# A change to a kernel

A Trainium2 kernel in raw Bass. Each change is traced through the code before it is run; then its result is given, and at the end why.

## The inputs

From the reference program:

~~~python
kernel_name = 'mk_adj_preln_d2_adj_r2_81eb5b'
_drawn_inputs = setup_inputs
def setup_inputs(seed: int=0):
    np.random.seed(seed)
    _w = jnp.asarray
    def _rec_inputs():
        import jax
        import jax.numpy as jnp
        _gk = jax.random.key(seed)
        x = -0.0005207 + 1.001 * jax.random.normal(jax.random.fold_in(_gk, 1), (8192, 128), jnp.float32)
        _w = (1.0 + jnp.arange(8192, dtype=jnp.float32)) ** (-0.5)
        _w = _w / _w.mean()
        _pij = jnp.clip(0.000488281 * _w[:, None] * _w[None, :], 0.0, 1.0)
        _a = jax.random.uniform(jax.random.fold_in(_gk, 2), (8192, 8192)) < _pij
        adj = _a.astype(jnp.int32)
        return (x, adj)
    x, adj = _rec_inputs()
    def _L0_gnn_setup():
        import jax, jax.numpy as jnp
        import numpy as np
        N = 4096
        D_IN = 128
        D_OUT = 128
        NEG_INF = -9000000000000000.0
        key = jax.random.key(seed)
        k1, k2, k3, k4 = jax.random.split(key, 4)
        node_features = jax.random.normal(k1, (N, D_IN), dtype=jnp.float32)
        adjacency_matrix = jax.random.randint(k2, (N, N), 0, 2, dtype=jnp.int32)
        W = jax.random.normal(k3, (D_OUT, D_IN), dtype=jnp.float32) / np.sqrt(D_IN)
        b_W = jnp.zeros((D_OUT,), dtype=jnp.float32)
        a_vec = jax.random.normal(k4, (2 * D_OUT,), dtype=jnp.float32) / np.sqrt(2 * D_OUT)
        b_a = jnp.zeros((1,), dtype=jnp.float32)
        return {'node_features': node_features, 'adjacency_matrix': adjacency_matrix, 'W': W, 'b_W': b_W, 'a_vec': a_vec, 'b_a': b_a}
    _L0_gnn_all = _L0_gnn_setup()
    _L0_gnn_in = {k: v for k, v in _L0_gnn_all.items() if k in ('W', 'b_W', 'a_vec', 'b_a')}
    del _L0_gnn_all
    def _L1_gnn_setup():
        import jax, jax.numpy as jnp
        import numpy as np
        N, F_IN, F_OUT = (4096, 128, 128)
        ALPHA = 0.2
        NEG = -9000000000000000.0
        key = jax.random.key(seed)
        k1, k2, k3, k4, k5 = jax.random.split(key, 5)
        h = jax.random.normal(k1, (N, F_IN), dtype=jnp.float32)
        adj = jax.random.randint(k2, (N, N), 0, 2, dtype=jnp.int32)
        W_w = jax.random.normal(k3, (F_IN, F_OUT), dtype=jnp.float32) / np.sqrt(F_IN)
        W_b = jax.random.normal(k4, (F_OUT,), dtype=jnp.float32) * 0.01
        a = jax.random.normal(k5, (2 * F_OUT, 1), dtype=jnp.float32) / np.sqrt(2 * F_OUT)
        return {'h': h, 'adj': adj, 'W_w': W_w, 'W_b': W_b, 'a': a}
    _L1_gnn_all = _L1_gnn_setup()
    _L1_gnn_in = {k: v for k, v in _L1_gnn_all.items() if k in ('W_w', 'W_b', 'a')}
    del _L1_gnn_all
    return {'x': x, 'adj': adj, 'L0_gnn_W': _L0_gnn_in['W'], 'L0_gnn_b_W': _L0_gnn_in['b_W'], 'L0_gnn_a_vec': _L0_gnn_in['a_vec'], 'L0_gnn_b_a': _L0_gnn_in['b_a'], 'L1_gnn_W_w': _L1_gnn_in['W_w'], 'L1_gnn_W_b': _L1_gnn_in['W_b'], 'L1_gnn_a': _L1_gnn_in['a']}
def setup_inputs(seed=0):
    import zlib
    import numpy as np
    out = dict(_drawn_inputs(seed))
    spreads = {'L0_gnn_b_W': (0.0, 0.1)}
    factors = {'L1_gnn_W_b': 6.954}
    for name, (base, spread) in spreads.items():
        noise = np.random.default_rng([zlib.crc32(name.encode()), seed]).standard_normal(out[name].shape)
        drawn = base * np.exp(spread * noise) if base else spread * noise
        out[name] = jnp.asarray(drawn.astype(out[name].dtype))
    for name, factor in factors.items():
        out[name] = (out[name] * factor).astype(out[name].dtype)
    return out
~~~

## The kernel

This version passes the check below. Parts that the changes do not touch are left out, as marked.

~~~python
import concourse.bass as bass
from concourse import mybir
from contextlib import ExitStack
import math
NODES = 8192
DIM = 128
LAYERS = 2
EPS = 1e-5
TILE = 128
TILES = NODES // TILE
ONE, POS_T, NEG_S = DIM, DIM + 1, DIM + 2
EXT = DIM + 3
# ... lines 13 to 18 left out
WORDS = NODES // PLANES
BANK = 512
QUARTERS = 4
QCOLS = NODES // QUARTERS
# ... lines 23 to 33 left out
X_GROUPS = TILES // X_GROUP
NODE_ROUNDS = 7
class EdgeList:
    def __init__(self, ident, tile, part, parts, cap, groups, chunks, base):
# ... lines 38 to 43 stand in the diff
        parts = 8 if t == 0 else 2 if t < 4 else 1
        cap = 48 if t == 0 else 32 if t < 8 else 24 if t < 20 else 16
        groups = 0 if t == 0 else 16 if t < 8 else 8
        mean = EDGES_PER_ROW * NODES * (math.sqrt(t + 1) - math.sqrt(t)) / math.sqrt(TILES) / parts
        chunks = math.ceil((mean + MARGIN * math.sqrt(mean)) / TILE)
        for part in range(parts):
            lists.append(EdgeList(len(lists), t, part, parts, cap, groups, chunks, base))
# ... lines 51 to 56 stand in the diff
MAX_PICKS = max(e.cap * e.chunks for e in LISTS)
class Unit:
    def __init__(self, tile, lists, first, last):
        self.tile, self.lists, self.first, self.last = tile, lists, first, last
def plan_rounds():
    heavy, light = list(range(12)), list(range(12, TILES))
    order = light[-10:]
    rest = light[:-10]
    for i in range(12):
        order += [heavy[i]] + rest[3 * i:3 * i + 3]
    order += rest[36:]
    extract = {}
    for k, t in enumerate(order):
        if t:
            extract.setdefault(k + 1, []).extend(OF_TILE[t])
        else:
            for v, e in enumerate(OF_TILE[0]):
                extract.setdefault(k + 3 + 4 * v, []).append(e)
    n = 0
    for k in sorted(extract):
        extract[k].sort(key=lambda e: e.tile == 0)
        for e in extract[k]:
            e.order, e.round = n, k
            n += 1
    units = []
    for t in range(TILES):
        if t == 0:
            units += [Unit(0, [e], i == 0, i == len(OF_TILE[0]) - 1) for i, e in enumerate(OF_TILE[0])]
        else:
            units.append(Unit(t, OF_TILE[t], True, True))
    waiting = sorted(units, key=lambda u: u.lists[-1].order)
    sums, k, budget = {}, NODE_ROUNDS + 1, 0
# ... lines 89 to 95 stand in the diff
                break
            if k < TILES and budget < min(size, 14):
                break
            budget -= size
            lists += len(u.lists)
            sums.setdefault(k, []).append(waiting.pop(0))
        k += 1
    return order, extract, units, sums, k
ORDER, EXTRACT, UNITS, SUMS, ROUNDS = plan_rounds()
TURN_0 = ORDER.index(0)
SUM_ORDER = [[u for k in range(ROUNDS) for u in SUMS.get(k, [])], UNITS]
FIRST_UNIT = [0, len(UNITS)]
U_OF = [{id(u): n for n, u in enumerate(us)} for us in SUM_ORDER]
FINISHED = [[u.tile for u in us if u.last] for us in SUM_ORDER]
F_OF = [{t: n for n, t in enumerate(ts)} for ts in FINISHED]
G_OF = []
for _us in SUM_ORDER:
    _n = len(G_OF) * len(LISTS)
    G_OF.append({e.id: _n + i for i, e in enumerate(e for u in _us for e in u.lists)})
GATHERED, SUMMED, _done, _slots = [{}, {}], [{}, {}], 0, [0] * LIST_SLOTS
for _l, _us in enumerate(SUM_ORDER):
    for _u in _us:
        for _e in _u.lists:
            _done += _e.chunks
            _slots[G_OF[_l][_e.id] % LIST_SLOTS] += _e.chunks
            SUMMED[_l][_e.id] = _done
            GATHERED[_l][_e.id] = _slots[G_OF[_l][_e.id] % LIST_SLOTS]
IN_ORDER = [[e for u in us for e in u.lists] for us in SUM_ORDER]
BY_G = IN_ORDER[0] + IN_ORDER[1]
KEPT = [sum(not e.groups and e.order <= n for e in LISTS) for n in range(len(LISTS))]
PARTIAL_OF = [{id(u): sum(not (v.first and v.last) for v in SUM_ORDER[l][:n]) + l * len(OF_TILE[0])
# ... lines 127 to 133 stand in the diff
    st_dram = [nc.dram_tensor(f"t_and_neg_s_{l}", (2, NODES), F32, kind="Internal").ap() for l in range(LAYERS)]
    x1_dram = nc.dram_tensor("x_after_layer_0", (NODES, DIM), F32, kind="Internal").ap()
    with ExitStack() as ctx:
        def sb(name, shape, dt):
            return ctx.enter_context(nc.sbuf_tensor(name, shape, dt))
# ... lines 139 to 142 left out
        adj_sb = sb("adj_sb", [128, ADJ_SLOTS, HCOLS], I32)
        sign_bytes, gathered_bytes = 2 * NODES, LIST_SLOTS * MAX_CHUNKS * TABLE * 4
        work = sb("work", [128, sign_bytes + gathered_bytes], FP8)
        sign = work[:, 0:sign_bytes].rearrange("p (s c) -> p s c", s=2)
        gathered = work[:, sign_bytes:sign_bytes + gathered_bytes].bitcast(F32).rearrange("p (s c d) -> p s c d", s=LIST_SLOTS, d=TABLE)
        member = sb("member", [128, CHUNKS * TILE], FP8)
# ... lines 149 to 152 left out
        found = sb("found", [128, 2, MAX_CAP], F32)
        found_i = sb("found_i", [128, 2, MAX_CAP], I32)
        word_i = sb("word_i", [128, 2, MAX_CAP], I32)
        bits = sb("bits", [128, 2, MAX_CAP * PLANES], I32)
        column = sb("column", [128, 2, MAX_CAP * PLANES], F32)
# ... lines 158 to 164 stand in the diff
        rank = sb("rank", [128, 2, MAX_CHUNKS], F32)
        at_rank = sb("at_rank", [128, 2, MAX_PICKS], F32)
        chosen_sum = sb("chosen_sum", [128, 2, MAX_CHUNKS], F32)
        source = sb("source", [128, CHUNKS], I32)
        row_of = sb("row_of", [128, CHUNKS], F32)
        degree = sb("degree", [128, len(LISTS)], F32)
        tile_degree = sb("tile_degree", [128, 2, 1], F32)
        true_degree = sb("true_degree", [128, QUARTERS * TILES], F32)
        overfull = sb("overfull", [128, len(LISTS)], F32)
# ... lines 174 to 196 left out
        ident_h = sb("ident_h", [128, PLANES, 128], F16)
        averager = sb("averager", [128, 128], F32)
        minus_half = sb("minus_half", [128, 1], F32)
        before = sb("before", [128, 2, 128], F32)
        count_h = sb("count_h", [128, MAX_CHUNKS * TILE], F16)
        word_part = sb("word_part", [128, WORDS], F16)
        bit_word = sb("bit_word", [128, PLANES], I32)
        plane_col = sb("plane_col", [128, PLANES], F32)
        count_s = sb("count_s", [128, MAX_CAP], F32)
# ... lines 206 to 220 left out
        degrees = sb("degrees", [128, 2], F32)
# ... lines 222 to 224 left out
        use_general = sb("use_general", [128, 1], I32)
# ... lines 226 to 234 left out
        cast_done, pack_done, words_kept = sem("cast_done"), sem("pack_done"), sem("words_kept")
        tops_done, degree_known, offset_ready, split_ready, member_ready, list_turned, list_ready = \
            sem("tops_done"), sem("degree_known"), sem("offset_ready"), sem("split_ready"), sem("member_ready"), \
            sem("list_turned"), sem("list_ready")
# ... lines 239 to 245 left out
        s_spread, z_done, leaky_done, prob_done, lone_done, weighted, chunk_summed = \
            sem("s_spread"), sem("z_done"), sem("leaky_done"), sem("prob_done"), sem("lone_done"), sem("weighted"), sem("chunk_summed")
# ... lines 248 to 255 left out
        units_in = [SUMS, {k: [u] for k, u in enumerate(UNITS)}]
        def tiles_of(units):
            return [u.tile for u in units if u.last]
        def lists_of(units):
            return [e for u in units for e in u.lists]
        def finish_index(l, t):
            return TILES * l + F_OF[l][t]
        def node_index(l, t):
            return t if l == 0 else TILES + F_OF[0][t]
# ... lines 265 to 274 left out
        def store_x_new(eng, l, t):
            n = finish_index(l, t)
            eng.wait_ge(x_done, n + 1)
            eng.dma_start(x_dst[l][t * TILE:(t + 1) * TILE, :], x_new[:, n % 4, :]).then_inc(x_stored[n % 4], 16)
        def store_table(eng, l, t):
            m = node_index(l, t)
# ... lines 281 to 288 left out
        def _(sp):
# ... lines 290 to 300 left out
            for k, t in enumerate(ORDER):
                for h in range(HALVES):
                    n = HALVES * k + h
                    if n >= ADJ_SLOTS:
                        sp.wait_ge(cast_done, QUARTERS // HALVES * (n - ADJ_SLOTS + 1))
# ... lines 306 to 316 left out
        def _(pool):
# ... lines 318 to 357 left out
            def node_sums(l, t):
# ... lines 359 to 365 left out
                else:
                    pool.wait_ge(summed_h, m)
                    pool.tensor_tensor(h_sum[:], h_sum[:], ext[:, m % EXT_SLOTS, 0:DIM], ALU.add).then_inc(summed_h, 1)
                pool.tensor_copy(nat_v[:, :, t:t + 1], ext[:, m % EXT_SLOTS, POS_T:NEG_S + 1].rearrange("p (c o) -> p c o", o=1)) \
                    .then_inc(st_kept, 1)
            def gather(l, e):
                g = G_OF[l][e.id]
                pool.wait_ge(list_ready, e.order + 1)
                if g >= LIST_SLOTS:
                    pool.wait_ge(chunk_summed, SUMMED[(g - LIST_SLOTS) // len(LISTS)][BY_G[g - LIST_SLOTS].id])
# ... lines 376 to 379 left out
            for k in range(ROUNDS + 1):
# ... lines 381 to 390 left out
                for t in tiles_of(SUMS.get(k - 1, [])):
                    power(node_index(1, t))
                for e in lists_of(SUMS.get(k + 1, [])):
                    gather(0, e)
            for t in tiles_of(SUMS.get(ROUNDS - 1, [])):
# ... lines 396 to 400 left out
        def _(pe):
# ... lines 402 to 413 left out
            def pack(k, q):
                pe.wait_ge(cast_done, QUARTERS * k + q + 1)
                if q == 0:
                    if k:
                        before_it = ORDER[k - 1]
                        if before_it:
                            pe.wait_ge(tops_done, max(e.order for e in OF_TILE[before_it]) + 1 - KEPT[max(e.order for e in OF_TILE[before_it])])
# ... lines 421 to 425 left out
                for b in range(PLANES // QUARTERS * q, PLANES // QUARTERS * (q + 1)):
                    for h in range(2):
                        first = WORDS * b + BANK * h
                        mm = pe.matmul(packed[:, BANK * h:BANK * (h + 1)], ident_h[:, b, :], sign[:, k % 2, first:first + BANK],
                                       start=False, stop=(b == PLANES - 1), skip_group_check=True)
                mm.then_inc(pack_done, 1)
            def offsets(e):
                pe.wait_ge(degree_known, e.order + 1)
                if e.order:
                    pe.wait_ge(list_ready, e.order)
                pe.matmul(ps_list[:, 0:1], before[:, 0, :], degree[:, e.id:e.id + 1], start=True, stop=True)
                pe.matmul(ps_list[:, 1:2], before[:, 1, :], degree[:, e.id:e.id + 1], start=True, stop=True).then_inc(offset_ready, 1)
            def turn_list(e):
                pe.wait_ge(split_ready, e.order + 1)
                pe.wait_ge(member_ready, e.order + 1)
                width, p = SEL_C + e.cap, e.order % 2
# ... lines 442 to 447 left out
                mm.then_inc(list_turned, 1)
            def spread_s(l, units):
                lists = lists_of(units)
                if not lists:
                    return
                first = G_OF[l][lists[0].id]
                pe.wait_ge(s_ready, l + 1)
                if first:
                    pe.wait_ge(z_done, first)
                for e in lists:
                    g = G_OF[l][e.id]
                    for c in range(e.chunks):
                        col = MAX_CHUNKS * (g % LIST_SLOTS) + c
                        for part in range(3):
                            mm = pe.matmul(ps_s[:, col:col + 1], member[:, TILE * (e.base + c):TILE * (e.base + c + 1)],
                                           s_parts[:, e.tile, part:part + 1], start=(part == 0), stop=(part == 2), skip_group_check=True)
                    mm.then_inc(s_spread, 1)
            def wait_bank(n):
                l = n // len(UNITS)
                u = SUM_ORDER[l][n % len(UNITS)]
                if u.first and u.last:
                    pe.wait_ge(x_done, finish_index(l, u.tile) + 1)
                else:
                    pe.wait_ge(part_done, PARTIAL_OF[l][id(u)] + 1)
            def sum_unit(l, u):
                n = FIRST_UNIT[l] + U_OF[l][id(u)]
                if n >= 2:
                    wait_bank(n - 2)
                to = acc[n % 2][:, 0:DIM + 1]
                if u.last:
                    pe.wait_ge(lone_done, finish_index(l, u.tile) + 1)
                    pe.wait_ge(mean_kept, l + 1)
                    pe.matmul(to, lone[:, finish_index(l, u.tile) % 2, :], mean_row[:], start=True, stop=False, skip_group_check=True)
                for e in u.lists:
                    g = G_OF[l][e.id]
                    pe.wait_ge(rows_gathered[g % LIST_SLOTS], 16 * GATHERED[l][e.id])
                    for c in range(e.chunks):
                        w = SUMMED[l][e.id] - e.chunks + c
                        pe.wait_ge(weighted, w + 1)
                        pe.matmul(to, weights[:, w % WEIGHT_SLOTS, :], gathered[:, g % LIST_SLOTS, c, 0:DIM + 1],
                                  start=(not u.last and e is u.lists[0] and c == 0), stop=(e is u.lists[-1] and c == e.chunks - 1),
                                  skip_group_check=True).then_inc(chunk_summed, 1)
# ... lines 490 to 505 left out
            for k in range(ROUNDS + 1):
                units, fresh = SUMS.get(k, []), [node_index(1, t) for t in tiles_of(SUMS.get(k - 1, []))]
                lists = EXTRACT.get(k, [])
                if k < NODE_ROUNDS:
# ... lines 510 to 512 left out
                    for q in range(QUARTERS):
                        for m in ms[len(ms) * q // QUARTERS:len(ms) * (q + 1) // QUARTERS]:
# ... lines 515 to 518 left out
                    for e in lists:
                        offsets(e)
                        turn_list(e)
                    continue
                if k == NODE_ROUNDS:
# ... lines 524 to 541 stand in the diff
                        turn(m)
# ... lines 543 to 548 stand in the diff
            close_nodes(1)
            pe.wait_ge(broken_known, 1)
            pe.wait_ge(mean_kept, 2)
            pe.matmul(ps_t[:, 0:n_flags], averager[:], broken[:], start=True, stop=True).then_inc(broken_counted, 1)
            spread_s(1, UNITS[:1])
            for i, u in enumerate(UNITS):
                spread_s(1, UNITS[i + 1:i + 2])
                sum_unit(1, u)
        @block.scalar
        def _(act):
            def cast(k, q):
                n = HALVES * k + q // 2
                act.wait_ge(adj_loaded[n % ADJ_SLOTS], 16 * (n // ADJ_SLOTS + 1))
                if k >= 2:
                    act.wait_ge(pack_done, QUARTERS * (k - 2) + q + 1)
                t, part = ORDER[k], q % 2
                nc.scalar.activation(sign[:, k % 2, QCOLS * q:QCOLS * (q + 1)], adj_sb[:, n % ADJ_SLOTS, QCOLS * part:QCOLS * (part + 1)],
                                     ACT.Relu, saturate=False, accum_out=true_degree[:, QUARTERS * t + q:QUARTERS * t + q + 1]).then_inc(cast_done, 1)
            def keep_words():
                act.wait_ge(pack_done, QUARTERS * (TURN_0 + 1))
                nc.scalar.copy(words_0[:], packed[:]).then_inc(words_kept, 1)
            def copy_turned(m):
                act.wait_ge(turned, m + 1)
                if m >= 2:
                    act.wait_ge(projected, m - 1)
                nc.scalar.copy(centred_t[:, m % 2, :], ps_t[:, 0:DIM]).then_inc(copied, 1)
# ... lines 575 to 578 left out
            def exp(l, e):
                g = G_OF[l][e.id]
                act.wait_ge(leaky_done, g + 1)
                if g >= LIST_SLOTS:
                    act.wait_ge(weighted, SUMMED[(g - LIST_SLOTS) // len(LISTS)][BY_G[g - LIST_SLOTS].id])
                nc.scalar.activation(prob[:, g % LIST_SLOTS, 0:e.chunks], leaky[:, g % LIST_SLOTS, 0:e.chunks], ACT.Exp).then_inc(prob_done, 1)
            def node_0(m):
                if m == 0:
                    copy_turned(0)
                if m + 1 < TILES:
                    copy_turned(m + 1)
                    if (m + 1) % X_GROUP == X_GROUP - 1 and (m + 1) // X_GROUP + X_SLOTS < X_GROUPS:
# ... lines 591 to 596 stand in the diff
                    ms = NODES_OF_ROUND[k]
# ... lines 598 to 627 stand in the diff
                exp(1, e)
        @block.vector
        def _(dve):
            steps = [0]
            def step(ins):
                steps[0] += 1
                ins.then_inc(dve_steps, 1)
                return steps[0]
            def settle(n=None):
                dve.wait_ge(dve_steps, steps[0] if n is None else n)
# ... lines 638 to 651 left out
            def node_centre(m):
# ... lines 653 to 659 left out
                nc.vector.tensor_scalar(var_eps[:, m % 2, :], mean_var[:, m % 2, 1:2], EPS, None, ALU.add).then_inc(var_done, 1)
            def node_ext(m):
# ... lines 662 to 667 left out
                nc.vector.scalar_tensor_tensor(out=ext[:, m % EXT_SLOTS, :], in0=ps_h[:, 0:EXT], scalar=rstd[:, m % 2, 0:1],
                                               in1=bias[m // TILES][:], op0=ALU.mult, op1=ALU.add).then_inc(ext_done, 1)
# ... lines 670 to 677 left out
            for l in range(LAYERS):
# ... lines 679 to 683 left out
                step(nc.vector.tensor_scalar(b_wide[l][:], ident[:], 0.0, b_raw[l][:, 0:1], ALU.mult, ALU.add))
            settle()
# ... lines 686 to 695 left out
            settle()
            for l in range(LAYERS):
                step(nc.vector.tensor_scalar(bias[l][:, ONE:ONE + 1], bias[l][:, ONE:ONE + 1], 1.0, None, ALU.add))
            nc.vector.tensor_tensor(bias[0][:, NEG_S:NEG_S + 1], bias[0][:, NEG_S:NEG_S + 1], b_a_sb[:], ALU.subtract) \
                .then_inc(setup_dve, 1)
            settle()
            dve.wait_ge(setup_dve, LAYERS + 1)
            dve.wait_ge(constants, N_CONST)
            def group_tops(e):
                if not e.groups:
                    return
                dve.wait_ge(pack_done, QUARTERS * (ORDER.index(e.tile) + 1))
                if e.order >= 2:
                    dve.wait_ge(list_ready, e.order - 1)
                stride = e.groups * e.parts
                for i in range(e.groups):
                    first = e.parts * i + e.part
                    ins = nc.vector.max(out=slots[:, e.order % 2, 8 * i:8 * (i + 1)], in_=packed[:, first:WORDS:stride])
                    if i == e.groups - 1:
                        ins.then_inc(tops_done, 1)
                    else:
                        step(ins)
            def largest_of(out, start, other, rounds):
                at = start
                for r in range(rounds):
                    best = step(nc.vector.max(out=out[:, 8 * r:8 * (r + 1)], in_=at))
                    if r < rounds - 1:
# ... lines 723 to 725 left out
                        settle()
                        at = to
            def word_tops(e):
                p = e.order % 2
                if e.groups:
                    dve.wait_ge(tops_done, e.order + 1 - KEPT[e.order])
                    settle()
                    n = 8 * e.groups
                    largest_of(found[:, p, 0:e.cap], slots[:, p, 0:n], [slots_b[:, p, 0:n], slots[:, p, 0:n]], e.cap // 8)
                else:
                    dve.wait_ge(words_kept, 1)
                    if e.order >= 2:
                        dve.wait_ge(list_ready, e.order - 1)
                    n = WORDS // e.parts
                    largest_of(found[:, p, 0:e.cap], words_0[:, e.part:WORDS:e.parts], [slots_b[:, p, 0:n], slots[:, p, 0:n]], e.cap // 8)
            def read_words(e):
                p = e.order % 2
                settle()
                step(nc.vector.tensor_scalar(found_i[:, p, 0:e.cap], found[:, p, 0:e.cap], float(WORDS), None, ALU.mult))
            def read_word(e):
                p = e.order % 2
                settle()
                step(nc.vector.tensor_scalar(word_i[:, p, 0:e.cap], found_i[:, p, 0:e.cap], WORDS - 1, None, ALU.bitwise_and))
            def wide(tile, e):
                return tile[:, e.order % 2, 0:e.cap * PLANES].rearrange("p (s b) -> p s b", b=PLANES)
            def read_bits(e):
                p, shape = e.order % 2, [128, e.cap, PLANES]
                step(nc.vector.tensor_tensor(wide(bits, e), found_i[:, p, 0:e.cap].unsqueeze(2).to_broadcast(shape),
                                             bit_word[:].unsqueeze(1).to_broadcast(shape), ALU.bitwise_and))
            def read_columns(e):
                p, shape = e.order % 2, [128, e.cap, PLANES]
                settle(steps[0] - 1)
                step(nc.vector.tensor_tensor(wide(column, e), word_i[:, p, 0:e.cap].unsqueeze(2).to_broadcast(shape),
                                             plane_col[:].unsqueeze(1).to_broadcast(shape), ALU.add))
            def edge_keys(e):
                p, n = e.order % 2, e.cap * PLANES
                settle()
                step(nc.vector.scalar_tensor_tensor(out=keys[:, p, 0:n], in0=bits[:, p, 0:n], scalar=0.0, in1=column[:, p, 0:n],
                                                    op0=ALU.not_equal, op1=ALU.mult))
            def edge_tops(e):
# ... lines 766 to 777 stand in the diff
                return step(nc.vector.tensor_copy(row_list[:, p, 0:2], ps_list[:, 0:2]))
            def spread_rows(e):
                p, n, width = e.order % 2, e.chunks * TILE, 2 + e.cap
                kept = keep_offsets(e)
                dve.wait_ge(dve_steps, kept)
                high = step(nc.vector.tensor_copy(list_hi[:, p, OFF_C:OFF_C + width], row_list[:, p, 0:width]))
                begin = step(nc.vector.tensor_scalar(begun[:, p, 0:n], count_h[:, 0:n], row_list[:, p, 0:1], None, ALU.is_ge, saturate=False))
                dve.wait_ge(dve_steps, high)
                nc.vector.tensor_tensor(list_lo[:, p, OFF_C:OFF_C + width], row_list[:, p, 0:width], list_hi[:, p, OFF_C:OFF_C + width],
                                        ALU.subtract).then_inc(split_ready, 1)
                dve.wait_ge(dve_steps, begin)
                nc.vector.scalar_tensor_tensor(out=member[:, TILE * e.base:TILE * e.base + n], in0=count_h[:, 0:n],
                                               scalar=row_list[:, p, 1:2], in1=begun[:, p, 0:n], op0=ALU.is_lt, op1=ALU.mult, saturate=False) \
                    .then_inc(member_ready, 1)
                step(nc.vector.tensor_scalar(overfull[:, e.id:e.id + 1], row_list[:, p, 1:2], float(-n), None, ALU.add))
            def choose_sources(e):
                p, c, width = e.order % 2, e.chunks, SEL_C + e.cap
                lists = ps_list[:, 0:width * c].rearrange("p (c w) -> p c w", w=width)
                shape = [128, c, e.cap]
                flat = at_rank[:, p, 0:c * e.cap].rearrange("p (c s) -> p c s", s=e.cap)
                dve.wait_ge(list_turned, e.order + 1)
                step(nc.vector.tensor_tensor(rank[:, p, 0:c], place[:, 0:c], lists[:, :, OFF_C:OFF_C + 1].rearrange("p c o -> p (c o)"),
                                             ALU.subtract))
                step(nc.vector.tensor_copy(row_of[:, e.base:e.base + c], lists[:, :, ROW_C:ROW_C + 1].rearrange("p c o -> p (c o)")))
                settle(steps[0] - 1)
                step(nc.vector.tensor_tensor(flat, count_s[:, 0:e.cap].unsqueeze(1).to_broadcast(shape),
                                             rank[:, p, 0:c].unsqueeze(2).to_broadcast(shape), ALU.is_equal))
                settle()
                step(nc.vector.tensor_tensor(flat, flat, lists[:, :, SEL_C:width], ALU.mult))
                settle()
                step(nc.vector.tensor_reduce(chosen_sum[:, p, 0:c], flat, AX.X, ALU.add))
                settle()
                nc.vector.tensor_scalar(source[:, e.base:e.base + c], chosen_sum[:, p, 0:c], -1.0, 0.0, ALU.add, ALU.max) \
                    .then_inc(list_ready, 1)
            def add_s_and_t(l, e):
                g = G_OF[l][e.id]
                slot = g % LIST_SLOTS
                dve.wait_ge(rows_gathered[slot], 16 * GATHERED[l][e.id])
                if g >= LIST_SLOTS:
                    dve.wait_ge(leaky_done, g - LIST_SLOTS + 1)
                nc.vector.tensor_tensor(z[:, slot, 0:e.chunks], ps_s[:, MAX_CHUNKS * slot:MAX_CHUNKS * slot + e.chunks],
                                        gathered[:, slot, 0:e.chunks, POS_T:POS_T + 1].rearrange("p c o -> p (c o)"), ALU.add) \
                    .then_inc(z_done, 1)
            def leak(l, e):
                g = G_OF[l][e.id]
                slot = g % LIST_SLOTS
                dve.wait_ge(z_done, g + 1)
                if g >= LIST_SLOTS:
                    dve.wait_ge(prob_done, g - LIST_SLOTS + 1)
                nc.vector.scalar_tensor_tensor(out=leaky[:, slot, 0:e.chunks], in0=z[:, slot, 0:e.chunks], scalar=LEAK,
                                               in1=z[:, slot, 0:e.chunks], op0=ALU.mult, op1=ALU.max).then_inc(leaky_done, 1)
            def mark_lone(l, u):
# ... lines 830 to 832 left out
                ids = [e.id for e in OF_TILE[u.tile]]
                of_tile = degree[:, ids[0]:ids[0] + 1]
                dve.wait_ge(degree_known, max(e.order for e in OF_TILE[u.tile]) + 1)
                if len(ids) > 1:
                    step(nc.vector.tensor_reduce(tile_degree[:, n % 2, :], degree[:, ids[0]:ids[-1] + 1], AX.X, ALU.add))
                    settle()
# ... lines 839 to 841 left out
                nc.vector.tensor_scalar(lone[:, n % 2, :], ident[:], of_tile, None, ALU.is_gt).then_inc(lone_done, 1)
            def weigh(l, e):
                g = G_OF[l][e.id]
                slot = g % LIST_SLOTS
                dve.wait_ge(prob_done, g + 1)
                dve.wait_ge(list_ready, e.order + 1)
                for c in range(e.chunks):
                    w = SUMMED[l][e.id] - e.chunks + c
                    if w >= WEIGHT_SLOTS:
                        dve.wait_ge(chunk_summed, w - WEIGHT_SLOTS + 1)
                    nc.vector.tensor_scalar(weights[:, w % WEIGHT_SLOTS, :], row_name[:], row_of[:, e.base + c:e.base + c + 1],
                                            prob[:, slot, c:c + 1], ALU.is_equal, ALU.mult).then_inc(weighted, 1)
            def add_part(l, u):
                n = FIRST_UNIT[l] + U_OF[l][id(u)]
                of = u.lists[-1]
                dve.wait_ge(chunk_summed, SUMMED[l][of.id])
                if u.first and u.last:
                    return
                here = acc[n % 2][:, 0:DIM + 1]
                if u.first:
                    nc.vector.tensor_copy(part_sum[:, 0, :], here).then_inc(part_done, 1)
                else:
                    dve.wait_ge(part_done, PARTIAL_OF[l][id(u)])
                    i = OF_TILE[0].index(of)
                    nc.vector.tensor_tensor(part_sum[:, i % 2, :], part_sum[:, 1 - i % 2, :], here, ALU.add).then_inc(part_done, 1)
            def whole(l, u):
                if u.first:
                    n = FIRST_UNIT[l] + U_OF[l][id(u)]
                    return acc[n % 2]
                return part_sum[:, (len(OF_TILE[u.tile]) - 1) % 2, :]
            def invert(l, u):
# ... lines 873 to 876 left out
                if not u.first:
                    dve.wait_ge(part_done, PARTIAL_OF[l][id(u)] + 1)
                nc.vector.reciprocal(rden[:, n % 2, :], whole(l, u)[:, DIM:DIM + 1]).then_inc(rden_done, 1)
            def finish(l, u):
# ... lines 881 to 888 left out
                ins = nc.vector.scalar_tensor_tensor(out=x_new[:, n % 4, :], in0=whole(l, u)[:, 0:DIM], scalar=rden[:, n % 2, :],
                                                     in1=x_old[:, n % 4, :], op0=ALU.mult, op1=ALU.add)
                ins.then_inc(x_done, 1)
            def keep_largest(l, k, values):
                step(nc.vector.tensor_reduce(largest[:, n_limits * l + k:n_limits * l + k + 1], values, AX.X, ALU.max,
                                             apply_absolute_value=True))
            def open_layer(l):
                dve.wait_ge(st_kept, TILES * (l + 1))
                t_all, neg_s = nat[:, 0:TILES], nat[:, TILES:2 * TILES]
                if l:
                    dve.wait_ge(s_spread, len(LISTS))
# ... lines 900 to 911 left out
                settle()
                nc.vector.tensor_copy(s_parts[:, :, 2], s_left[:, 1, :]).then_inc(s_ready, 1)
                dve.wait_ge(mean_ready, l + 1)
                nc.vector.tensor_copy(mean_row[:, 0:DIM], ps_t[:, 0:DIM]).then_inc(mean_kept, 1)
            def mark_broken():
# ... lines 917 to 923 stand in the diff
                settle()
                step(nc.vector.tensor_tensor(broken[:, 0:LAYERS * n_limits], largest[:], limit_row[:], ALU.is_gt))
                step(nc.vector.tensor_tensor(broken[:, n_flags - 2:n_flags - 1], degrees[:, 0:1], degrees[:, 1:2], ALU.not_equal))
                step(nc.vector.tensor_scalar(broken[:, n_flags - 1:n_flags], fullest[:], 0.0, None, ALU.is_gt))
                settle()
                dve.engine_nop().then_inc(broken_known, 1)
            def choose_path():
                dve.wait_ge(broken_counted, 1)
# ... lines 932 to 938 stand in the diff
                read_bits(e)
                read_columns(e)
# ... lines 941 to 948 stand in the diff
                if k < NODE_ROUNDS:
                    for e in lists:
                        group_tops(e)
# ... lines 952 to 957 left out
                    for e in lists:
                        rest_of(e)
                    continue
# ... lines 961 to 970 stand in the diff
                    word_tops(e)
                for m in fresh:
                    node_stats(m)
                for e in head:
                    read_words(e)
                for m in fresh:
                    node_mean(m)
                for e in head:
                    read_word(e)
                for m in fresh:
                    node_centre(m)
# ... lines 982 to 1005 stand in the diff
                    rest_of(e)
            open_layer(1)
            mark_broken()
            choose_path()
            def scores(u):
                dve.wait_ge(s_spread, G_OF[1][u.lists[-1].id] + 1)
                for e in u.lists:
                    add_s_and_t(1, e)
                for e in u.lists:
                    leak(1, e)
            scores(UNITS[0])
            for i, u in enumerate(UNITS):
# ... lines 1018 to 1020 left out
                for e in u.lists:
                    weigh(1, e)
# ... lines 1023 to 1050 left out
            def step(ins):
                done[0] += 1
                assert done[0] <= steps
                ins.then_inc(counter, 1)
                eng.wait_ge(counter, base + done[0])
                eng.nop(nofuse=True)
# ... lines 1057 to 1138 left out
        def _(dve):
            node_steps, row_steps = 5, 7
            with dve.If(dve.value_load(use_general[0:1, 0:1]) > 0):
                for l in range(LAYERS):
                    g = G[l]
                    with dve.Fori(0, TILES) as t:
# ... lines 1145 to 1151 left out
                        nc.vector.tensor_scalar(var_eps[:, 0, :], mean_var[:, 0, 1:2], EPS, None, ALU.add).then_inc(g.x_normal, 1)
# ... lines 1153 to 1166 left out
                    with dve.Fori(0, TILES) as t:
# ... lines 1168 to 1184 left out
                        nc.vector.scalar_tensor_tensor(out=x_new[:, 0, :], in0=acc[0][:, 0:DIM], scalar=row_scale,
                                                       in1=x_old[:, 0, :], op0=ALU.mult, op1=ALU.add).then_inc(g.x_done, 1)
# ... lines 1187 to 1189 left out
def kernel(**inputs):
# ... lines 1191 to 1196 left out
    for name in _INS:
        a = _np.ascontiguousarray(inputs[name])
        arrays[f"in_{name}_dram"] = a
        args.append(nc.dram_tensor(f"in_{name}_dram", a.shape, _mybir.dt.from_np(a.dtype), kind="ExternalInput").ap())
    args.append(nc.dram_tensor("out_0_dram", (NODES, DIM), _mybir.dt.float32, kind="ExternalOutput").ap())
# ... lines 1202 to 1204 left out
~~~

## The check

Each version is built for the chip and then run in the instruction-level simulator with its race detector on. The run must end, and the outputs must be finite and agree with the reference within bounds. A version can fail by a data race, a semaphore race, a deadlock, NaN or inf, wrong values, a read of memory that it has not written, or a refusal by the build. The simulator fills memory that was never written with NaN and refuses most reads of bytes that still belong to an earlier tile. The race detector takes semaphore waits and drains, with what follows from them, as order. Queue order serves between TensorE's matmuls and transposes, except in the row-tile case below; on another engine it does not order a compute instruction's write after an earlier compute instruction's read, whatever the distance. It also counts as data races, when nothing orders them, two engines on one PSUM bank and 32-partition quadrant, reads included; two matmuls from different row tiles of one tiling mode into one bank and quadrant; and two Pool instructions in which different Q7 cores both read or both write the same 16 partitions, the cores being counted from each operand's start partition. A wait on an engine's compute instruction covers its earlier compute instructions. Most reads of SBUF or PSUM bytes last written under another tensor's name are refused, padding included.

## Change 1, to the kernel above

~~~diff
--- before.py
+++ after.py
@@ -38,6 +38,7 @@
         self.id, self.tile, self.part, self.parts = ident, tile, part, parts
         self.cap, self.groups, self.chunks, self.base = cap, groups, chunks, base
         self.order = None
+        self.first = None
 def plan_lists():
     lists, base = [], 0
     for t in range(TILES):
@@ -51,6 +52,9 @@
             base += chunks
     return lists, base
 LISTS, CHUNKS = plan_lists()
+EDGE_SLOTS = 0
+for _e in LISTS:
+    _e.first, EDGE_SLOTS = EDGE_SLOTS, EDGE_SLOTS + _e.cap
 OF_TILE = [[e for e in LISTS if e.tile == t] for t in range(TILES)]
 MAX_CHUNKS = max(e.chunks for e in LISTS)
 MAX_CAP = max(e.cap for e in LISTS)
@@ -89,7 +93,7 @@
     while waiting:
         budget = min(budget + 7, 14)
         lists = 0
-        while waiting and waiting[0].lists[-1].round < k and lists + len(waiting[0].lists) <= 2:
+        while waiting and waiting[0].lists[-1].round + 1 < k and lists + len(waiting[0].lists) <= 2:
             u = waiting[0]
             size = sum(e.chunks for e in u.lists)
             if k < TILES and budget < size and lists:
@@ -127,7 +131,8 @@
                for n, u in enumerate(SUM_ORDER[l])} for l in range(LAYERS)]
 NODES_OF_ROUND = [list(range(TILES * k // NODE_ROUNDS, TILES * (k + 1) // NODE_ROUNDS)) for k in range(NODE_ROUNDS)]
 def gat_kernel(nc, x, adj, w_0, b_w_0, a_vec_0, b_a_0, w_1, b_w_1, a_1, out):
-    F32, F16, BF16, I32, FP8 = mybir.dt.float32, mybir.dt.float16, mybir.dt.bfloat16, mybir.dt.int32, mybir.dt.float8e4
+    F32, F16, BF16, I8, I32, FP8 = (mybir.dt.float32, mybir.dt.float16, mybir.dt.bfloat16, mybir.dt.int8, mybir.dt.int32,
+                                     mybir.dt.float8e4)
     ALU, ACT, AX = mybir.AluOpType, mybir.ActivationFunctionType, mybir.AxisListType
     ds = bass.ds
     table = [nc.dram_tensor(f"node_table_{l}", (NODES, TABLE), F32, kind="Internal").ap() for l in range(LAYERS)]
@@ -158,7 +163,7 @@
         keys = sb("keys", [128, 2, MAX_CAP * PLANES], F32)
         keys_b = column
         row_list = sb("row_list", [128, 2, 2 + MAX_CAP], F32)
-        is_edge = sb("is_edge", [128, 2, MAX_CAP], F32)
+        is_edge = sb("is_edge", [128, EDGE_SLOTS], I8)
         list_hi = sb("list_hi", [128, 2, SEL_C + MAX_CAP], BF16)
         list_lo = sb("list_lo", [128, 2, SEL_C + MAX_CAP], BF16)
         begun = sb("begun", [128, 2, MAX_CHUNKS * TILE], FP8)
@@ -524,18 +529,18 @@
                     close_nodes(0)
                 if k < TILES:
                     pack(k, 0)
-                spread_s(0, units)
+                for e in lists[:1]:
+                    if e.parts == 1:
+                        offsets(e)
                 if k < TILES:
                     pack(k, 1)
                 if fresh:
                     turn(fresh[0])
-                for e in lists[:1]:
-                    offsets(e)
                 if k < TILES:
                     pack(k, 2)
-                for u in units:
-                    sum_unit(0, u)
                 for e in lists[:1]:
+                    if e.parts > 1:
+                        offsets(e)
                     turn_list(e)
                 for i, m in enumerate(fresh):
                     if i:
@@ -543,6 +548,9 @@
                     project(m)
                 if k < TILES:
                     pack(k, 3)
+                spread_s(0, SUMS.get(k + 1, []))
+                for u in units:
+                    sum_unit(0, u)
                 for e in lists[1:]:
                     offsets(e)
                     turn_list(e)
@@ -591,6 +599,11 @@
                         load_x((m + 1) // X_GROUP + X_SLOTS)
                 if m:
                     store_table(act, 0, m - 1)
+            def cast_ahead(k, q):
+                if k + 1 < TILES:
+                    cast(k + 1, q)
+            for q in range(QUARTERS):
+                cast(0, q)
             for k in range(ROUNDS + 1):
                 units, fresh = SUMS.get(k, []), tiles_of(SUMS.get(k - 1, []))
                 if k < NODE_ROUNDS:
@@ -598,30 +611,26 @@
                     for q in range(QUARTERS):
                         for m in ms[len(ms) * q // QUARTERS:len(ms) * (q + 1) // QUARTERS]:
                             node_0(m)
-                        cast(k, q)
+                        cast_ahead(k, q)
                     continue
                 if k == NODE_ROUNDS:
                     store_table(act, 0, TILES - 1)
                 if k == TURN_0 + 1:
                     keep_words()
-                if k < TILES:
-                    cast(k, 0)
+                cast_ahead(k, 0)
+                for e in lists_of(units):
+                    exp(0, e)
+                cast_ahead(k, 1)
+                for t in fresh:
+                    store_x_new(act, 0, t)
+                for t in fresh:
+                    copy_turned(node_index(1, t))
+                cast_ahead(k, 2)
                 for t in tiles_of(SUMS.get(k - 2, [])):
                     store_table(act, 1, t)
-                if k < TILES:
-                    cast(k, 1)
-                for e in lists_of(units):
-                    exp(0, e)
-                for t in fresh:
-                    store_x_new(act, 0, t)
-                if k < TILES:
-                    cast(k, 2)
-                for t in fresh:
-                    copy_turned(node_index(1, t))
                 for t in tiles_of(SUMS.get(k, [])):
                     load_x_old(act, 0, t)
-                if k < TILES:
-                    cast(k, 3)
+                cast_ahead(k, 3)
             for t in tiles_of(SUMS.get(ROUNDS - 1, [])):
                 store_table(act, 1, t)
             for e in IN_ORDER[1]:
@@ -766,12 +775,19 @@
                 p, n = e.order % 2, e.cap * PLANES
                 settle()
                 largest_of(row_list[:, p, 2:2 + e.cap], keys[:, p, 0:n], [keys_b[:, p, 0:n], keys[:, p, 0:n]], e.cap // 8)
+            def know_degree(e):
+                if e.parts > 1:
+                    return
+                dve.wait_ge(cast_done, QUARTERS * (ORDER.index(e.tile) + 1))
+                nc.vector.tensor_reduce(degree[:, e.id:e.id + 1], true_degree[:, QUARTERS * e.tile:QUARTERS * (e.tile + 1)], AX.X, ALU.add) \
+                    .then_inc(degree_known, 1)
             def count_edges(e):
-                p = e.order % 2
+                p, found_in = e.order % 2, is_edge[:, e.first:e.first + e.cap]
                 settle()
-                step(nc.vector.tensor_scalar(is_edge[:, p, 0:e.cap], row_list[:, p, 2:2 + e.cap], 0.0, None, ALU.is_gt))
-                settle()
-                nc.vector.tensor_reduce(degree[:, e.id:e.id + 1], is_edge[:, p, 0:e.cap], AX.X, ALU.add).then_inc(degree_known, 1)
+                step(nc.vector.tensor_scalar(found_in, row_list[:, p, 2:2 + e.cap], 0.0, None, ALU.is_gt))
+                if e.parts > 1:
+                    settle()
+                    nc.vector.tensor_reduce(degree[:, e.id:e.id + 1], found_in, AX.X, ALU.add).then_inc(degree_known, 1)
             def keep_offsets(e):
                 p = e.order % 2
                 dve.wait_ge(offset_ready, e.order + 1)
@@ -917,7 +933,7 @@
                 for l in range(LAYERS):
                     for k in range(n_limits):
                         step(nc.vector.memset(limit_row[:, n_limits * l + k:n_limits * l + k + 1], LIMITS[k]))
-                step(nc.vector.tensor_reduce(degrees[:, 0:1], degree[:], AX.X, ALU.add))
+                step(nc.vector.tensor_reduce(degrees[:, 0:1], is_edge[:], AX.X, ALU.add))
                 dve.wait_ge(cast_done, QUARTERS * TILES)
                 step(nc.vector.tensor_reduce(degrees[:, 1:2], true_degree[:], AX.X, ALU.add))
                 step(nc.vector.tensor_reduce(fullest[:], overfull[:], AX.X, ALU.max))
@@ -932,7 +948,7 @@
                 step(nc.vector.tensor_reduce(verdict[:], ps_t[:, 0:n_flags], AX.X, ALU.max))
                 settle()
                 nc.vector.tensor_scalar(use_general[:], verdict[:], 0.0, None, ALU.is_gt).then_inc(path_known, 1)
-            def rest_of(e):
+            def find_edges(e):
                 word_tops(e)
                 read_words(e)
                 read_word(e)
@@ -941,8 +957,16 @@
                 edge_keys(e)
                 edge_tops(e)
                 count_edges(e)
+            pending = []
+            def choose_pending():
+                while pending:
+                    choose_sources(pending.pop())
+            def rest_of(e):
+                know_degree(e)
+                choose_pending()
+                find_edges(e)
                 spread_rows(e)
-                choose_sources(e)
+                pending.append(e)
             for k in range(ROUNDS + 1):
                 units, done = SUMS.get(k, []), SUMS.get(k - 1, [])
                 lists, fresh = EXTRACT.get(k, []), [node_index(1, t) for t in tiles_of(done)]
@@ -961,10 +985,19 @@
                 if k == NODE_ROUNDS:
                     open_layer(0)
                 head = lists[:1]
+                for e in lists:
+                    group_tops(e)
+                for e in head:
+                    know_degree(e)
+                choose_pending()
+                if units:
+                    dve.wait_ge(s_spread, G_OF[0][lists_of(units)[-1].id] + 1)
+                for e in lists_of(units):
+                    add_s_and_t(0, e)
                 for u in done:
                     invert(0, u)
-                for e in lists:
-                    group_tops(e)
+                for e in lists_of(units):
+                    leak(0, e)
                 for u in done:
                     finish(0, u)
                 for e in head:
@@ -982,24 +1015,16 @@
                 for e in head:
                     read_bits(e)
                     read_columns(e)
-                if units:
-                    dve.wait_ge(s_spread, G_OF[0][lists_of(units)[-1].id] + 1)
-                for e in lists_of(units):
-                    add_s_and_t(0, e)
-                for e in head:
                     edge_keys(e)
-                for e in lists_of(units):
-                    leak(0, e)
-                for e in head:
                     edge_tops(e)
                     count_edges(e)
                 for u in units:
                     mark_lone(0, u)
-                    for e in u.lists:
-                        weigh(0, e)
                 for e in head:
                     spread_rows(e)
-                    choose_sources(e)
+                    pending.append(e)
+                for e in lists_of(units):
+                    weigh(0, e)
                 for m in fresh:
                     node_ext(m)
                 for e in lists[1:]:
~~~

### Trace

1. The hunks in order:
 - `EdgeList.first`, `EDGE_SLOTS`: running column offsets, one `cap`-wide strip per list.
 - `plan_rounds`: a unit is now summed when `round + 1 < k`, one round later than before.
 - Dtypes: `I8` is added. `is_edge` goes from F32 `[128, 2, MAX_CAP]` to I8 `[128, EDGE_SLOTS]`.
 - TensorE: `offsets` for a one-part head moves ahead of `pack(k, 1)`; `spread_s` runs for round k+1; `sum_unit` moves after `pack(k, 3)`.
 - ScalarE: `cast` runs one tile ahead (`cast_ahead`); `exp`, `store_x_new` and `copy_turned` are reordered.
 - VectorE: `know_degree` takes `degree` from `true_degree` for one-part lists; `count_edges` writes the I8 strip.
 - `mark_broken`: `degrees[:, 0:1]` sums `is_edge`.
 - VectorE rounds: `choose_sources` is deferred through `pending`; `group_tops`, `add_s_and_t`, `leak` and `weigh` move.

2. `is_edge` first. Strips are disjoint: `_e.first, EDGE_SLOTS = EDGE_SLOTS, EDGE_SLOTS + _e.cap`. Every list runs `count_edges` once, so every column is written before `mark_broken` reduces them. The output `degrees` is F32, and the strip is SBUF on VectorE, which handles 1-byte dtypes with FP32 compute. Size: tile 0 has 8 × 48 = 384; tiles 1 to 3 have 6 × 32 = 192; tiles 4 to 7 have 128; tiles 8 to 19 have 12 × 24 = 288; the other 44 have 704. That is 1696 bytes against the old 2 × 48 × 4 = 384, a small growth. The unsettled write in the one-part case is followed by later `settle()` calls before the reduction. Closed.

3. Does `degree_known` still count in list order? A one-part list increments it in `know_degree`, a multi-part list in `count_edges`, one increment each. Within a round the head comes first and `rest_of` follows for the others. All are on VectorE, so the k-th increment belongs to list k. The read of `true_degree` waits for `cast_done` at `QUARTERS * (ORDER.index(e.tile) + 1)`, which covers all four quarters. Closed.

4. Casting ahead: `cast(k+1, q)` waits for `pack_done` at `QUARTERS * (k - 1) + q + 1`, which is the pack of tile k-1 from the previous round, so the sign slot is free. `keep_words` at round `TURN_0 + 1` = 11 waits for `pack_done` 44, and `cast(10, ...)` was already issued in round 9, so `keep_words` does not stand in front of its own producer. Nothing circular is found here.

5. Now the early rounds under deferral. In rounds 1 to 6 there is one list each. Round k on VectorE runs `group_tops(e)`, then `rest_of(e)`: `know_degree`, `choose_pending`, `find_edges`, `spread_rows`, append. Take round 3, list order 2: `group_tops` waits `list_ready >= 1`. List 0 was chosen by `choose_pending` in round 2, so `list_ready` is 1. Then list 1 is chosen, once TensorE has turned it in round 2. TensorE `offsets` for order 2 needs `list_ready >= 2`, which that choice supplies. These rounds run.

6. Which lists fall where after that? `order = light[-10:]`, so positions 0 to 9 are one-part tiles, extracted in rounds 1 to 10. Heavy tile i stands at position 10 + 4i. Tile 0 is at position 10, and its lists go to `k + 3 + 4 * v` = 13, 17, 21 and on. Positions 11, 12, 13 are `rest` tiles, all light with one part, extracted in rounds 12, 13, 14. Tile 1 is at position 14, hence round 15, with `parts = 2` and `groups = 16`.
 Orders: rounds 1 to 10 give 0 to 9; round 11 none; round 12 gives 10; round 13 gives 11 and tile 0's first list, 12; round 14 gives 13; round 15 gives 14 and 15, both lists of tile 1.

7. Can the new placement of `group_tops` stand before a choice it waits on? The new round body on VectorE reads:
 `for e in lists: group_tops(e)`, then `for e in head: know_degree(e)`, then `choose_pending()`.
 `group_tops` has `if e.order >= 2: dve.wait_ge(list_ready, e.order - 1)`. For the head of order n this needs lists 0 to n-2. The pending one is n-1, so the head passes. For a second list, order n+1, it needs `list_ready >= n`, which includes list n-1, the pending one.

8. Round 13 tests this harmlessly: the second list is tile 0's, with `groups = 0`, and `group_tops` returns at `if not e.groups`. Its `rest_of` then chooses list 11, bringing `list_ready` to 12, with 12 pending. Round 14: order 13 waits for 12 and passes; `choose_pending` chooses list 12, bringing `list_ready` to 13; list 13 is appended by the head branch, and there is no `lists[1:]` to choose it.

9. Round 15: `group_tops` of order 14 waits `list_ready >= 13`, which holds. Then `group_tops` of order 15 waits `list_ready >= 14`. The fourteenth increment is the `.then_inc(list_ready, 1)` at the end of `choose_sources` for list 13. That call is issued by `choose_pending()` a few lines further down the same VectorE program, behind the wait. The value stays 13. Does another engine increment it? Among the printed lines only `choose_sources` does, and the waits elsewhere (`gather`: `e.order + 1`) fit exactly one increment per list.

10. Did the earlier code have the same shape? It called `choose_sources(e)` within round 14, so list 13 was ready before round 15's `group_tops`. The deferral together with the unmoved bound `e.order - 1` makes the circle. The other engines then stop behind it: TensorE's `pack(15, 0)` waits `tops_done` through tile 1's last list, whose increment is that blocked `group_tops`.

11. The remaining places, briefly. `spread_s` for round k+1 waits `z_done` for lists of round k, and VectorE issues that `add_s_and_t` without needing TensorE work later than the spread. `sum_unit` keeps its `weighted` and `rows_gathered` waits. The parity buffers `row_list`, `begun` and `list_hi` are reused two lists on, after the intervening choice. No race shows up in the printed lines before round 15.

12. Weighing: the VectorE queue waits in round 15 on an increment that it issues itself afterwards. The wait does not depend on data or timing, so every schedule meets it. Data race or wrong value would need an earlier, unprinted cause. The forecast is a hang, with VectorE at `list_ready >= 14` and `list_ready` at 13.

Verdict before the run: it deadlocks (chance of passing: 3 in 100).

### Result

The version deadlocked.

~~~text
DeadlockException: Deadlock detected!
simulate(): machine quiescent with 37 timeline(s) still parked — deadlock:
  core 0 I-12282: parked on SemWait { wait: SyncWait { sync_type: semaphore, id: 145, ant_name: Some("leaky_done"), wait_mode: sem_ge_imm, wait_value: Some(12), wait_reg: None }, receive_overhead_ns: 4 }
  core 0 I-131: parked on SemWait { wait: SyncWait { sync_type: semaphore, id: 111, ant_name: Some("cast_done"), wait_mode: sem_ge_imm, wait_value: Some(66), wait_reg: None }, receive_overhead_ns: 0 }
  core 0 I-1362: parked on SemWait { wait: SyncWait { sync_type: semaphore, id: 124, ant_name: Some("var_done"), wait_mode: sem_ge_imm, wait_value: Some(75), wait_reg: None }, receive_overhead_ns: 8 }
  core 0 I-16203: parked on SemWait { wait: SyncWait { sync_type: semaphore, id: 120, ant_name: Some("list_ready"), wait_mode: sem_ge_imm, wait_value: Some(14), wait_reg: None }, receive_overhead_ns: 7 }
[cut]
~~~

## Trying a fix

Step 9 found it. `I-16203`, parked on `list_ready` 14, is taken as VectorE's `group_tops` for order 15, standing before `choose_pending()`, which supplies that count. `leaky_done` 12 and `cast_done` 66 fit ScalarE stopping behind it in round 15. The message is cut.

~~~diff
--- before.py
+++ after.py
@@ -986,9 +986,10 @@
                     open_layer(0)
                 head = lists[:1]
-                for e in lists:
+                for e in head:
                     group_tops(e)
-                for e in head:
                     know_degree(e)
                 choose_pending()
+                for e in lists[1:]:
+                    group_tops(e)
                 if units:
                     dve.wait_ge(s_spread, G_OF[0][lists_of(units)[-1].id] + 1)
~~~

The head needs lists only up to two before it, so it may stay ahead. The second list's `group_tops` now follows the pending choice, whose `list_turned` TensorE supplies in the previous round, before `pack(k, 0)` waits for `tops_done`. Rounds 15, 19 and 23 gain the same order. The remaining risk is a later circle: two fresh tiles put `project` before `sum_unit`, while `weigh` may wait for `chunk_summed`; `WEIGHT_SLOTS` is not printed. Chance of passing: 77 in 100.

The patched version passed the check.

The pass bears out that the second list's `group_tops` ahead of the pending choice was the fault; rounds 19 and 23 held the same circle, which the failing run did not reach. The feared `project` and `weigh` circle, which rested partly on left-out lines, did not occur. The patched version was not run on a chip. The patch cures the fault by moving the wait behind its supplier. In rounds 15, 19 and 23 it gives up the second list's `group_tops` ahead of the choice, and `pack(k, 0)` waits with it.

## Why change 1 failed

The deciding rule is that an in-order queue cannot pass a wait on its own later increment. The Trainium skill's page "PSUM — Partial Sum Buffer" states that the VectorE queue is strictly first in, first out. Before the change, `choose_sources(e)` ran in the same round as its list, so every earlier round's list was counted before the next round's `group_tops`. A chip would hang too; not run there.

The trace in hindsight. The forecast was right, and by the true cause. Step 9 decided it, with steps 6 to 8 giving the orders. Step 5 rested partly on left-out lines of the early-round loop, and step 11 on the left-out body of `turn_list`. The result bears out that rounds before 15 do not stop. Step 11's view of the remaining places is consistent with the patched version's pass.

To carry over. When a producer call is deferred to a later point on the same engine, recompute every wait that stands before that point and needs its semaphore, directly or through another engine's work, and run the first round in which a second list reaches that wait (round 15 here; in round 13 the second list returns before it) rather than only rounds with one list.
